# A change to a kernel

A Trainium2 kernel in raw Bass. Each change is traced through the code before it is run; then its result is given, and at the end why.

## The inputs

From the reference program:

~~~python
kernel_name = 'mk_gnn_preln_d2_gnn_r64_512ac5'
~~~

The reference program's inputs, by name, type and shape:

~~~text
x: float32 [100000, 128]
src: int32 [25000]
dst: int32 [25000]
edge_attr_128: float32 [25000, 128]
L0_gnn_msg_W1: float32 [384, 128]
L0_gnn_msg_b1: float32 [128]
L0_gnn_msg_W2: float32 [128, 128]
L0_gnn_msg_b2: float32 [128]
L0_gnn_upd_W1: float32 [256, 128]
L0_gnn_upd_b1: float32 [128]
L0_gnn_upd_W2: float32 [128, 128]
L0_gnn_upd_b2: float32 [128]
L0_gnn_ln_gamma: float32 [128]
L0_gnn_ln_beta: float32 [128]
L1_gnn_u: float32 [64, 128]
L1_gnn_W1a: float32 [256, 256]
L1_gnn_b1a: float32 [256]
L1_gnn_W1b: float32 [256, 128]
L1_gnn_b1b: float32 [128]
L1_gnn_W2a: float32 [384, 256]
L1_gnn_b2a: float32 [256]
L1_gnn_W2b: float32 [256, 128]
L1_gnn_b2b: float32 [128]
~~~

## The kernel

This version passes the check below. Parts that the changes do not touch are left out, as marked.

~~~python
from contextlib import ExitStack
import concourse.bass as bass
from concourse import mybir
F32 = mybir.dt.float32
BF16 = mybir.dt.bfloat16
I32 = mybir.dt.int32
ALU = mybir.AluOpType
ACT = mybir.ActivationFunctionType
P = 128
TILES = 4
GROUP = TILES * P
LN_EPS = 1e-5
NO_ROW = 1 << 20
class At:
    def __init__(self, turn, slot, per):
        self.turn, self.slot, self.per = turn, slot, per
    @staticmethod
    def number(i, per):
        return At(i // per, i % per, per)
    def __add__(self, lag):
        return At(self.turn + (self.slot + lag) // self.per, (self.slot + lag) % self.per, self.per)
    @property
    def index(self):
        return self.turn * self.per + self.slot
    @property
    def done(self):
        return self.turn * self.per + (self.slot + 1)
    def ring(self, n):
        return self.slot % n
    def uses(self, n, each=1):
        return self.turn * (self.per // n * each) + (self.slot // n + 1) * each
    def inside(self, groups):
        return not isinstance(self.turn, int) or 0 <= self.index < groups
    def quarter(self):
        return self.slot % 4, At(self.turn, self.slot // 4, self.per // 4)
def steps(eng, body, first, end, loop_turns, per):
    a, b = loop_turns
    if b > a:
        for i in range(first, a * per):
            body(At.number(i, per))
        with eng.Fori(a, b) as turn:
            for slot in range(per):
                body(At(turn, slot, per))
    for i in range(b * per if b > a else first, end):
        body(At.number(i, per))
def ring_landed(g, n, dmas=1):
    return g.uses(n, 16 * dmas)
def build(nc, x, edge_attr_T, src_cols, dst_cols, next_cols, dst_rows, prev_rows,
          msg_W1, msg_b1, msg_W2, msg_b2, upd_W1, upd_b1, upd_W2, upd_b2, ln_gamma, ln_beta,
          glob_u, W1a, b1a, W1b, b1b, W2a, b2a, W2b, b2b, out):
    n_nodes, D = x.shape
    NG = -(-n_nodes // GROUP)
# ... lines 53 to 60 stand in the diff
    carry_d = nc.dram_tensor("carry_scratch", [3, EG + 1], F32, kind="Internal").ap()
    ctx = ExitStack()
    with ctx:
        def sb(name, shape, dt=F32):
            return ctx.enter_context(nc.sbuf_tensor(name, shape, dt))
        def sem(name):
            return ctx.enter_context(nc.semaphore(name))
        def sems(prefix, names):
            return {n: sem(f"{prefix}_{n}") for n in names.split()}
        def slot_sems(name, n):
            return [sem(f"{name}{k}") for k in range(n)]
        ident = sb("ident", [P, P])
        eps = sb("eps", [P, 1])
        gamma_b = sb("gamma_b", [P, P])
        beta_b = sb("beta_b", [P, P])
        b2b_b = sb("b2b_b", [P, P])
        msg_W1s = sb("msg_W1s", [P, 3, P])
        msg_W2s = sb("msg_W2s", [P, 1, P])
        upd_W1s = sb("upd_W1s", [P, 2, P])
        upd_W2s = sb("upd_W2s", [P, 1, P])
        W1as = sb("W1as", [P, 2, 2 * P])
        W1bs = sb("W1bs", [P, 2, P])
        W2as = sb("W2as", [P, 3, 2 * P])
        W2bs = sb("W2bs", [P, 2, P])
        cols = sb("cols", [P, 10])
        MSG_B1, MSG_B2, UPD_B1, B1A, B1B, B2A, GLOB = 0, 1, 2, 3, 5, 6, 8
        b2a_full = sb("b2a_full", [P, 2])
        ones3 = sb("ones3", [3, P], BF16)
        bias_f = sb("bias_f", [1, 2, P])
        bias_rest = sb("bias_rest", [1, 2, 2, P])
        bias_parts = sb("bias_parts", [1, 3, 2, GROUP], BF16)
        bias_rows = sb("bias_rows", [3, 2, GROUP], BF16)
        UPD_B2, B2B = 0, 1
        dstc = sb("dstc", [P, EG, TILES], I32)
# ... lines 95 to 121 stand in the diff
        b_zT, b_sum, b_agg, b_same, b_rcount = take(2), take(2), take(2), take(2), take(2)
# ... lines 123 to 128 stand in the diff
                    return [sb(f"{name}_{what}{k}", [P, 12, *shape]) for k in range(2)]
                self.stats = two("stats", 6)
                self.both, self.diff, self.sq = two("both"), two("diff"), two("sq")
# ... lines 132 to 134 left out
        bank = [ctx.enter_context(nc.psum_tensor(f"bank{k}", big, F32)) for k in range(8)]
        hT_ps, v0_ps, v1_ps, o_ps, d_ps = bank[0:5]
        a_ps = bank[5:8]
        weights_in, bias_cols_in, edge_lists_in, bias_rows_in = map(
            sem, ("weights_in", "bias_cols_in", "edge_lists_in", "bias_rows_in"))
        ident_ready, const_ready, bias_chain, glob_ready, b2a_ready, norms_clear = map(
            sem, ("ident_ready", "const_ready", "bias_chain", "glob_ready", "b2a_ready", "norms_clear"))
        L = sems("lists", "idx idx_out same count ends_out ends_in carry carry_out carry_in rcount rcount_out")
        N = sems("n", "stats link var sd norms xn hT_ps hT u_ps uT d_ps t that scaled xb x1 "
                      "x1n h1T_ps h1T v0_ps v1_ps v0T v1T o_ps out")
        n_x_in, n_x1_stored, n_out_stored = slot_sems("n_x_in", 4), slot_sems("n_x1_stored", 8), slot_sems("n_out_stored", 2)
# ... lines 146 to 160 stand in the diff
                eng.wait_ge(s, 16 * dmas * len(range(k, groups, len(slots))))
        def first_phase_done(eng):
            eng.wait_ge(N["out"], NG)
            eng.wait_ge(A["new"], EG)
# ... lines 165 to 172 stand in the diff
                    eng.lower_val(count_)
# ... lines 174 to 179 stand in the diff
            rows = t[n_nodes - GROUP:n_nodes, :] if last_group(g) else t[bass.ds(g.index * GROUP, GROUP), :]
            return rows.rearrange("(p j) f -> p (j f)", p=P)
        def edge_rows(t, g):
            return t[bass.ds(g.index * GROUP, GROUP), :].rearrange("(j p) f -> p j f", p=P)
        def tiles(t):
            return t[:, :].rearrange("p (j f) -> p j f", j=TILES)
        def tile(t, j):
            return t[:, j * P:(j + 1) * P]
        def list_row(t, g):
            return t[bass.ds(g.index, 1), :].broadcast_to([P, GROUP])
        def idx_cols(t, g):
            return t[bass.ds(g.index, 1), :, :].rearrange("o p j -> (o p) j")
# ... lines 192 to 234 stand in the diff
                    if (g + -4).inside(NG):
# ... lines 236 to 241 stand in the diff
                    r = f.ring(2)
                    if (f + -2).inside(EG):
                        sp.wait_ge(a_xs_in[r], ring_landed(f + -2, 2, TILES))
                        sp.wait_ge(a_xd_in[r], ring_landed(f + -2, 2, TILES))
                    sp.dma_start(srcidx[r][:, :], idx_cols(src_cols, f)).then_inc(a_idx_in[r], 16)
                    sp.dma_start(dstidx[r][:, :], idx_cols(dst_cols, f)).then_inc(a_idx_in[r], 16)
                f = e
                if q == 1 and f.inside(EG):
                    if (f + -1).inside(EG):
                        sp.wait_ge(A["sum"], (f + -1).done)
                    sp.dma_start(a_same[0][:, :], list_row(same_d, f)).then_inc(a_same_in[0], 16)
                f = e + -2
                if q == 2 and f.inside(EG):
                    sp.wait_ge(A["new"], f.done)
                    sp.dma_start(edge_rows(x1_edge, f), tiles(a_new[0])).then_inc(a_stored[0], 16)
                f = e + 1
                if q == 3 and f.inside(EG):
                    r = f.ring(2)
                    if (f + -2).inside(EG):
                        sp.wait_ge(A["m_ps"], (f + -2).done)
                    sp.dma_start(a_attrT[r][:, :], edge_attr_T[:, bass.ds(f.index * GROUP, GROUP)]).then_inc(a_attr_in[r], 16)
                g = i + -3
                if g.inside(NG):
                    sp.wait_ge(N["x1"], g.done)
                    if last_group(g):
                        p = g + -1
                        sp.wait_ge(n_x1_stored[p.ring(8)], ring_landed(p, 8))
                    sp.dma_start(node_rows(x1, g), n_x1[g.ring(8)][:, :]).then_inc(n_x1_stored[g.ring(8)], 16)
                g = i + -8
                if g.inside(NG):
                    sp.wait_ge(N["out"], g.done)
                    if last_group(g):
# ... lines 274 to 297 stand in the diff
                    if (g + -4).inside(EG):
                        sp.wait_ge(B["xb"], (g + -4).done)
                        sp.wait_ge(B["xdn"], (g + -4).done)
                    sp.dma_start(tiles(b_xd[r]), edge_rows(x1_edge, g)).then_inc(b_xd_in[r], 16)
                g = i + 1
                if g.inside(EG):
# ... lines 304 to 306 left out
                    sp.dma_start(b_attrT[r][:, :], edge_attr_T[:, bass.ds(g.index * GROUP, GROUP)]).then_inc(b_attr_in[r], 16)
                g = i
                if g.inside(EG):
# ... lines 310 to 312 left out
                    sp.dma_start(b_same[r][:, :], list_row(same_d, g)).then_inc(b_same_in[r], 16)
                    sp.dma_start(b_rcount[r][:, :], list_row(rcount_d, g)).then_inc(b_same_in[r], 16)
                    r = g.ring(4)
# ... lines 316 to 322 stand in the diff
        def _(pe):
            def transpose4(ps, src):
                for j in range(TILES):
                    last = pe.transpose(tile(ps, j), tile(src, j), ident[:, :])
# ... lines 327 to 341 left out
            pe.wait_ge(weights_in, 16 * N_WEIGHT_DMAS)
            pe.wait_ge(bias_cols_in, 16 * N_COL_DMAS)
# ... lines 344 to 351 left out
            def step(i):
# ... lines 353 to 414 left out
            def edge_step(i):
# ... lines 416 to 418 left out
                if g.inside(EG):
                    r = g.ring(2)
                    pe.wait_ge(B["sT"], g.done)
                    pe.wait_ge(b_attr_in[r], ring_landed(g, 2))
                    product(m_ps[0], W1as, 0, [(0, b_sT[r]), (1, b_attrT[r])])
                    product(m_ps[1], W1as, 1, [(0, b_sT[r]), (1, b_attrT[r])]).then_inc(B["m_ps"], 1)
                g = i + -1
                if g.inside(EG):
# ... lines 427 to 430 left out
                    product(u_ps[1], W2as, 1, [(0, b_dT[r]), (1, b_agg[r])]).then_inc(B["u_ps"], 1)
                g = i
                if g.inside(EG):
                    r = g.ring(2)
                    pe.wait_ge(B["mT"], g.done)
                    product(z_ps, W1bs, 0, [(0, b_mT[0][r]), (1, b_mT[1][r])]).then_inc(B["z_ps"], 1)
# ... lines 437 to 444 left out
                if g.inside(EG):
                    r = g.ring(2)
                    if (g + -1).inside(EG):
                        pe.wait_ge(B["new"], (g + -1).done)
# ... lines 449 to 455 stand in the diff
            def relu(out_, in_, bias=None):
                if bias is None:
                    return act.activation(out_[:, :], in_[:, :], ACT.Relu)
                return act.activation(out_[:, :], in_[:, :], ACT.Relu, bias=bias)
            def col(k):
                return cols[:, k:k + 1]
            def root(norms, r):
                return act.activation(norms.sd[r][:, :], norms.sumsq[r][:, :], ACT.Sqrt, bias=eps[:, :], scale=1.0 / D)
            def norm(norms, r, stream, dst, src):
                for j in range(TILES):
                    c = stream * TILES + j
# ... lines 467 to 472 stand in the diff
            def step(i):
                q, e = i.quarter()
# ... lines 475 to 481 left out
                if q == 1 and f.inside(EG):
                    act.wait_ge(A["u_ps"], f.done)
                    relu(a_uT[0], a_ps[2], col(UPD_B1)).then_inc(A["uT"], 1)
# ... lines 485 to 489 left out
                if g.inside(NG):
                    act.wait_ge(N["u_ps"], g.done)
                    relu(n_uT[g.ring(2)], v0_ps, col(UPD_B1)).then_inc(N["uT"], 1)
# ... lines 493 to 496 left out
                if g.inside(NG):
                    if (g + -2).inside(NG):
                        act.wait_ge(N["scaled"], (g + -2).done)
                    norm(node_norms, b.ring(2), 1, n_that[g.ring(2)], n_t[g.ring(2)]).then_inc(N["that"], 1)
# ... lines 501 to 539 left out
            def edge_step(i):
# ... lines 541 to 543 left out
                if g.inside(EG):
# ... lines 545 to 547 left out
                    relu(b_mT[1][r], m_ps[1], col(B1A + 1)).then_inc(B["mT"], 1)
# ... lines 549 to 555 left out
                if g.inside(EG):
# ... lines 557 to 560 left out
                    act.activation(b_zT[r][:, :], z_ps[:, :], ACT.Identity, bias=col(B1B)).then_inc(B["zT"], 1)
# ... lines 562 to 566 left out
                if g.inside(EG):
                    r = g.ring(2)
                    act.wait_ge(B["s_ps"], g.done)
                    relu(b_sT[r], ta_ps).then_inc(B["sT"], 1)
# ... lines 571 to 577 stand in the diff
            def stats(norms, r, stream, src):
                for j in range(TILES):
                    last = dve.bn_stats(norms.stats[r][:, stream * TILES + j, :], tile(src, j))
                return last
            def variances(norms, r, link, n):
                s = norms.stats[r]
                dve.tensor_tensor(norms.both[r][:, :], s[:, :, 2], s[:, :, 5], ALU.add)
                dve.tensor_tensor(norms.diff[r][:, :], s[:, :, 1], s[:, :, 4], ALU.subtract).then_inc(link, 1)
                dve.wait_ge(link, 3 * n - 2)
                dve.scalar_tensor_tensor(out=norms.mean[r][:, :], in0=norms.diff[r][:, :], scalar=-0.5, in1=s[:, :, 1],
                                         op0=ALU.mult, op1=ALU.add)
                dve.scalar_tensor_tensor(out=norms.sq[r][:, :], in0=norms.diff[r][:, :], scalar=D / 4.0,
                                         in1=norms.diff[r][:, :], op0=ALU.mult, op1=ALU.mult).then_inc(link, 1)
                dve.wait_ge(link, 3 * n - 1)
                return dve.tensor_tensor(norms.sumsq[r][:, :], norms.sq[r][:, :], norms.both[r][:, :], ALU.add)
            def invert(norms, r, link, n):
                dve.reciprocal(norms.rstd[r][:, :], norms.sd[r][:, :]).then_inc(link, 1)
# ... lines 595 to 610 left out
            dve.memset(zeros_r, 0.0).then_inc(const_ready, 1)
            dve.wait_ge(const_ready, 1)
            dve.wait_ge(bias_cols_in, 16 * N_COL_DMAS)
# ... lines 614 to 617 left out
            for k in range(3):
                for b in range(2):
                    dve.tensor_copy(wide(k)[:, b, :, :],
                                    rests[k][:, b, :].unsqueeze(1).broadcast_to([1, TILES, P])).then_inc(bias_chain, 1)
                n += 2
                dve.wait_ge(bias_chain, n)
                if k < 2:
                    dve.tensor_tensor(rests[k + 1], rests[k], wide(k)[:, :, 0, :], ALU.subtract).then_inc(bias_chain, 1)
                    n += 1
                    dve.wait_ge(bias_chain, n)
            dve.wait_ge(glob_ready, 1)
            dve.tensor_tensor(b2a_full[:, :], bank[0][:, 0:2], cols[:, B2A:B2A + 2], ALU.add).then_inc(b2a_ready, 1)
            dve.wait_ge(edge_lists_in, 64)
            dve.tensor_tensor(samec[:, :, :], dstc[:, :, :], nextc[:, :, :], ALU.is_equal).then_inc(L["idx"], 1)
            dve.wait_ge(L["idx"], 1)
# ... lines 633 to 654 stand in the diff
                if b.inside(NG + 5):
                    dve.wait_ge(N["sd"], b.done)
                    invert(node_norms, b.ring(2), N["link"], b.done).then_inc(N["norms"], 1)
                g = i + 1
                if g.inside(NG):
                    norm(node_norms, b.ring(2), 0, n_xn[g.ring(4)], n_x[g.ring(4)]).then_inc(N["xn"], 1)
# ... lines 661 to 669 left out
                if g.inside(NG):
                    dve.wait_ge(N["o_ps"], g.done)
                    if (g + -2).inside(NG):
                        dve.wait_ge(n_out_stored[g.ring(2)], ring_landed(g + -2, 2))
# ... lines 674 to 699 left out
                if g.inside(NG):
                    dve.wait_ge(N["x1"], g.done)
# ... lines 702 to 711 left out
                if q == 2 and eb.inside(EG):
                    dve.wait_ge(a_xs_in[eb.ring(2)], ring_landed(eb, 2, TILES))
                    stats(edge_norms, eb.ring(2), 0, a_xs[eb.ring(2)])
                    dve.wait_ge(a_xd_in[eb.ring(2)], ring_landed(eb, 2, TILES))
                    stats(edge_norms, eb.ring(2), 1, a_xd[eb.ring(2)]).then_inc(A["stats"], 1)
                f = e + -1
                if q == 3 and f.inside(EG):
                    dve.wait_ge(A["o_ps"], f.done)
                    dve.scalar_tensor_tensor(out=a_t[0][:, :], in0=a_xdn[f.ring(2)][:, :], scalar=0.0,
                                             in1=a_ps[2][:, :], op0=ALU.max, op1=ALU.add).then_inc(A["t"], 1)
                if q == 3 and eb.inside(EG + 2):
                    if f.inside(EG):
                        dve.wait_ge(A["t"], f.done)
                        stats(edge_norms, eb.ring(2), 2, a_t[0]).then_inc(A["t_stats"], 1)
                        dve.wait_ge(A["t_stats"], f.done)
# ... lines 727 to 733 stand in the diff
                if g.inside(EG):
                    r = g.ring(2)
                    dve.wait_ge(b_same_in[r], ring_landed(g, 2, 2))
                    dve.wait_ge(B["zT"], g.done)
                    before = 0.0
                    if (g + -1).inside(EG):
                        dve.wait_ge(B["sum"], (g + -1).done)
                        before = b_sum[1 - r][:, GROUP - 1:GROUP]
                    dve.tensor_tensor_scan(b_sum[r][:, :], b_same[r][:, :], b_zT[r][:, :], before, ALU.mult, ALU.add
                                           ).then_inc(B["sum"], 1)
                    dve.wait_ge(B["sum"], g.done)
                    dve.tensor_tensor(b_agg[r][:, :], b_sum[r][:, :], b_rcount[r][:, :], ALU.mult).then_inc(B["agg"], 1)
                g = i + 1
                if g.inside(EG):
# ... lines 748 to 750 left out
                    norm(edge_norms, r, 0, b_xsn[r], b_xs[g.ring(4)]).then_inc(B["xsn"], 1)
                    norm(edge_norms, r, 1, b_xdn[r], b_xd[g.ring(4)]).then_inc(B["xdn"], 1)
                g = i + 2
                if g.inside(EG):
                    r = g.ring(2)
                    dve.wait_ge(b_src_in[g.ring(4)], ring_landed(g, 4, TILES))
                    stats(edge_norms, r, 0, b_xs[g.ring(4)])
                    dve.wait_ge(b_xd_in[g.ring(4)], ring_landed(g, 4))
# ... lines 759 to 762 left out
                if g.inside(EG):
                    dve.wait_ge(B["o_ps"], g.done)
                    dve.wait_ge(B["xb"], g.done)
                    if (g + -4).inside(EG):
                        dve.wait_ge(b_scattered[g.ring(4)], ring_landed(g + -4, 4, TILES))
# ... lines 768 to 774 stand in the diff
            pool.memset(ident[:, :], 0.0).then_inc(ident_ready, 1)
# ... lines 776 to 784 stand in the diff
                pool.indirect_dma_start(out=tile(dst, j), out_offset=None, in_=table,
                                        in_offset=bass.IndirectOffsetOnAxis(ap=idx[:, j:j + 1], axis=0)
                                        ).then_inc(semaphore, 16)
            def scatter(table, idx, src, semaphore):
                for j in range(TILES):
                    pool.indirect_dma_start(out=table, in_=tile(src, j), in_offset=None,
                                            out_offset=bass.IndirectOffsetOnAxis(ap=idx[:, j:j + 1], axis=0),
                                            bounds_check=n_nodes - 1, oob_is_err=False).then_inc(semaphore, 16)
            def step(i):
                q, e = i.quarter()
                g = i + -2
                if g.inside(NG):
                    s = g.ring(2)
                    pool.wait_ge(N["that"], g.done)
                    over_tiles(n_scaled[s], n_that[s], gamma_b, ALU.mult).then_inc(N["scaled"], 1)
                    pool.wait_ge(N["scaled"], g.done)
# ... lines 801 to 807 stand in the diff
                if f.inside(EG):
                    first = q in (1, 3)
                    if first:
                        waits = [(a_idx_in[r], ring_landed(f, 2, 2))]
                        if (f + -2).inside(EG):
                            waits.append((A["xsn" if q == 1 else "xdn"], (f + -2).done))
                            if q == 3:
                                waits.append((A["xb"], (f + -2).done))
                        wait_all(pool, waits)
                    for j in ((0, 1) if first else (2, 3)):
# ... lines 818 to 821 left out
                if q == 2 and e.inside(EG):
                    pool.wait_ge(a_xd_in[e.ring(2)], ring_landed(e, 2, TILES))
                    if (e + -2).inside(EG):
                        pool.wait_ge(A["new"], (e + -2).done)
                    over_tiles(a_xb[e.ring(2)], a_xd[e.ring(2)], beta_b, ALU.add).then_inc(A["xb"], 1)
                f = e + -2
                if q == 1 and f.inside(EG):
# ... lines 829 to 831 left out
                    over_tiles(a_scaled[0], a_that[0], gamma_b, ALU.mult).then_inc(A["scaled"], 1)
                    pool.wait_ge(A["scaled"], f.done)
                    if (f + -1).inside(EG):
# ... lines 835 to 855 stand in the diff
                    r = g.ring(4)
                    waits = [(b_idx_in[r], ring_landed(g, 4))]
                    if (g + -4).inside(EG):
# ... lines 859 to 865 stand in the diff
                    pool.wait_ge(b_xd_in[r], ring_landed(g, 4))
                    if (g + -4).inside(EG):
                        pool.wait_ge(B["new"], (g + -4).done)
                    over_tiles(b_xb[r], b_xd[r], b2b_b, ALU.add).then_inc(B["xb"], 1)
                g = i + -3
                if g.inside(EG):
# ... lines 872 to 878 stand in the diff
    import concourse.bacc as bacc
    from concourse.bass_utils import run_bass_kernel_spmd
    a = {k: np.ascontiguousarray(v) for k, v in inputs.items()}
    n_edges = a["src"].shape[0]
    groups = -(-n_edges // GROUP)
    pad = groups * GROUP - n_edges
    def padded(v, fill):
        return np.concatenate([v, np.full((pad,) + v.shape[1:], fill, v.dtype)])
    def columns(v):
        return np.ascontiguousarray(v.reshape(groups, TILES, P).transpose(0, 2, 1))
    dst, none = a["dst"], np.full(1, -1, a["dst"].dtype)
# ... lines 890 to 908 left out
~~~

## The check

Each version is built for the chip and then run in the instruction-level simulator with its race detector on. The run must end, and the outputs must be finite and agree with the reference within bounds. A version can fail by a data race, a semaphore race, a deadlock, NaN or inf, wrong values, a read of memory that it has not written, or a refusal by the build. The simulator fills memory that was never written with NaN and refuses most reads of bytes that still belong to an earlier tile.

## Change 1, to the kernel above

~~~diff
--- before.py
+++ after.py
@@ -53,8 +53,12 @@
     EG = src_cols.shape[0]
     n_edges = EG * GROUP
     assert D == P and NG > 12 and EG >= 8
-    x1 = nc.dram_tensor("x1_scratch", [n_nodes, D], F32, kind="Internal").ap()
-    x1_edge = nc.dram_tensor("x1_edge_scratch", [n_edges, D], F32, kind="Internal").ap()
+    x1_table = nc.dram_tensor("x1_scratch", [n_nodes + n_edges, D], F32, kind="Internal").ap()
+    x1, x1_edge = x1_table[0:n_nodes, :], x1_table[n_nodes:n_nodes + n_edges, :]
+    MAP_COLS = -(-n_nodes // P)
+    row_map = nc.dram_tensor("row_map_scratch", [P * MAP_COLS, 1], I32, kind="Internal").ap()
+    edge_row_d = nc.dram_tensor("edge_row_scratch", [EG, P, TILES], I32, kind="Internal").ap()
+    src_row_d = nc.dram_tensor("src_row_scratch", [EG, P, TILES], I32, kind="Internal").ap()
     same_d = nc.dram_tensor("same_scratch", [EG, GROUP], F32, kind="Internal").ap()
     rcount_d = nc.dram_tensor("rcount_scratch", [EG, GROUP], F32, kind="Internal").ap()
     rowidx_d = nc.dram_tensor("rowidx_scratch", [EG, P, TILES], I32, kind="Internal").ap()
@@ -95,27 +99,29 @@
         nextc = sb("nextc", [P, EG, TILES], I32)
         samec = sb("samec", [P, EG, TILES])
         rowidx = sb("rowidx", [P, EG, TILES], I32)
+        edge_row = sb("edge_row", [P, EG, TILES], I32)
+        own_row = sb("own_row", [P, MAP_COLS], I32)
         ends = sb("ends", [1, 2, EG])
         carries = sb("carries", [1, EG + 1])
         carry_in = sb("carry_in", [EG, 1])
         big = [P, GROUP]
         n_taken = [0]
-        room = [sb(f"room{k}", big) for k in range(62)]
+        room = [sb(f"room{k}", big) for k in range(64)]
         def take(n):
             n_taken[0] += n
             return room[n_taken[0] - n:n_taken[0]]
-        (dstr, prevr, samer, ones_r, zeros_r, count, through, count2, count3, rcount) = [
-            room[40 + k][0:EG, :].bitcast(I32) if k < 2 else room[40 + k][0:EG, :] for k in range(10)]
+        dstr, prevr = (sb(w, [EG, GROUP], I32)[:, :] for w in ("dstr", "prevr"))
+        samer, ones_r, zeros_r, count, through, count2, count3, rcount = (
+            sb(w, [EG, GROUP])[:, :] for w in ("samer", "ones_r", "zeros_r", "count", "through", "count2", "count3", "rcount"))
         n_x, n_xn, n_x1 = take(4), take(4), take(8)
         n_out, n_x1n = take(2), take(2)
-        n_t, n_that, n_scaled, n_xb = take(2), take(2), take(2), take(2)
+        n_t, n_that, n_scaled, n_xb = take(2), take(2), take(2), take(4)
         n_hT, n_uT, n_h1T, n_v0T, n_v1T = take(2), take(2), take(2), take(2), take(2)
         a_xs, a_xd, a_xsn, a_xdn, a_xb = take(2), take(2), take(1), take(2), take(2)
         a_attrT, a_sT, a_dT = take(2), take(1), take(2)
         a_mT, a_zT, a_sum, a_uT = take(1), take(1), take(2), take(1)
         a_t, a_that, a_scaled, a_new, a_same = take(1), take(1), take(1), take(1), take(1)
         n_taken[0] = 0
-        p_rows = take(4)
         b_xs, b_xd, b_xb, b_new = take(4), take(4), take(4), take(4)
         b_xsn, b_xdn, b_attrT, b_sT, b_dT = take(2), take(2), take(2), take(2), take(2)
         b_mT, b_uT = [take(2), take(2)], [take(2), take(2)]
@@ -123,6 +129,8 @@
         srcidx = [sb(f"srcidx_{k}", [P, TILES], I32) for k in range(4)]
         dstidx = [sb(f"dstidx_{k}", [P, TILES], I32) for k in range(2)]
         outidx = [sb(f"outidx_{k}", [P, TILES], I32) for k in range(4)]
+        map_idx = [sb(f"map_idx_{k}", [P, TILES], I32) for k in range(2)]
+        map_rows = [sb(f"map_rows_{k}", [P, TILES], I32) for k in range(2)]
         class Norms:
             def __init__(self, name):
                 def two(what, *shape):
@@ -146,15 +154,19 @@
         A = sems("a", "stats t_stats link var sd norms xsn xdn s_ps d_ps sT dT m_ps mT z_ps zT sum u_ps uT o_ps xb t that scaled new")
         a_idx_in, a_xs_in, a_xd_in, a_attr_in = (slot_sems(f"a_{w}_in", 2) for w in ("idx", "xs", "xd", "attr"))
         a_same_in, a_stored = slot_sems("a_same_in", 1), slot_sems("a_stored", 1)
-        p_rows_in, p_scattered = slot_sems("p_rows_in", 4), slot_sems("p_scattered", 4)
+        map_own_ready, map_own_in = sem("map_own_ready"), sem("map_own_in")
+        map_set_in, map_set, map_get_in, map_got, map_stored = (
+            slot_sems(f"map_{w}", 2) for w in ("set_in", "set", "get_in", "got", "stored"))
         B = sems("b", "stats link var sd norms xsn xdn s_ps d_ps sT dT m_ps mT z_ps zT sum agg u_ps uT o_ps xb new")
         b_src_in, b_scattered, b_outidx_in = (slot_sems(f"b_{w}", 4) for w in ("src_in", "scattered", "outidx_in"))
         b_idx_in, b_xd_in, b_attr_in, b_same_in = (slot_sems(f"b_{w}_in", n) for w, n in (("idx", 4), ("xd", 4), ("attr", 2), ("same", 2)))
         N_WEIGHT_DMAS = 11
         N_COL_DMAS = 11
-        A_STEPS = (-8, max(NG + 9, 4 * (EG + 2)))
+        MAP_TURNS = -(-EG // 4)
+        A_STEPS = (-8, max(NG + 9, 4 * (EG + 2), 8 * MAP_TURNS + 2 * (EG + 1)))
         A_LOOP = (2, min((NG - 4) // 8, (EG - 2) // 2))
-        P_STEPS, P_LOOP = (0, EG + 1), (1, EG // 4)
+        SET_STEPS, SET_LOOP = (0, 8 * MAP_TURNS), (2, min(A_LOOP[1], (EG - 1) // 4))
+        GET_STEPS, GET_LOOP = (8 * MAP_TURNS, A_STEPS[1]), (MAP_TURNS + 1, min(A_LOOP[1], MAP_TURNS + (EG - 1) // 4))
         B_STEPS, B_LOOP = (-4, EG + 3), (1, (EG - 4) // 4)
         def all_landed(eng, slots, groups, dmas=1):
             for k, s in enumerate(slots):
@@ -165,8 +177,6 @@
             all_landed(eng, n_x1_stored, NG)
             all_landed(eng, n_out_stored, NG)
             all_landed(eng, a_stored, EG)
-        def patch_done(eng):
-            all_landed(eng, p_scattered, EG, TILES)
         def wait_all(eng, pairs):
             for _, count_ in pairs:
                 if not isinstance(count_, int):
@@ -174,6 +184,9 @@
             eng.wait_ge(ident_ready, 2)
             for semaphore, count_ in pairs:
                 eng.wait_ge(semaphore, count_)
+        NO_LOOP = (0, 0)
+        def map_group(i):
+            return At(i.turn, i.slot // 2, 4)
         def last_group(g):
             return isinstance(g.turn, int) and g.index == NG - 1
         def node_rows(t, g):
@@ -192,43 +205,48 @@
         block = ctx.enter_context(nc.Block())
         @block.sync
         def _(sp):
-            for col, src, k in ((MSG_B1, msg_b1, 1), (MSG_B2, msg_b2, 1), (UPD_B1, upd_b1, 1), (B1A, b1a, 2),
-                                (B1B, b1b, 1), (B2A, b2a, 2), (GLOB, glob_u[0, :], 1)):
-                for h in range(k):
-                    sp.dma_start(cols[:, col + h:col + h + 1],
-                                 src[h * P:(h + 1) * P].rearrange("(p o) -> p o", o=1)).then_inc(bias_cols_in, 16)
-            sp.dma_start(bias_f[:, UPD_B2, :], upd_b2.rearrange("(o f) -> o f", o=1)).then_inc(bias_cols_in, 16)
-            sp.dma_start(bias_f[:, B2B, :], b2b.rearrange("(o f) -> o f", o=1)).then_inc(bias_cols_in, 16)
-            for dst, src in ((gamma_b, ln_gamma), (beta_b, ln_beta), (b2b_b, b2b)):
-                sp.dma_start(dst[:, :], src.rearrange("(o f) -> o f", o=1).broadcast_to([P, P])).then_inc(weights_in, 16)
-            for dst, src in ((msg_W1s, msg_W1), (msg_W2s, msg_W2), (upd_W1s, upd_W1), (upd_W2s, upd_W2),
-                             (W1as, W1a), (W1bs, W1b), (W2as, W2a), (W2bs, W2b)):
-                sp.dma_start(dst[:, :, :], src.rearrange("(k p) n -> p k n", p=P)).then_inc(weights_in, 16)
             sp.dma_start(dstc[:, :, :], dst_cols.rearrange("g p j -> p g j")).then_inc(edge_lists_in, 16)
             sp.dma_start(nextc[:, :, :], next_cols.rearrange("g p j -> p g j")).then_inc(edge_lists_in, 16)
             sp.dma_start(dstr, dst_rows).then_inc(edge_lists_in, 16)
             sp.dma_start(prevr, prev_rows).then_inc(edge_lists_in, 16)
-            sp.wait_ge(bias_chain, 8)
-            for k in range(3):
-                sp.dma_start(bias_rows[k:k + 1, :, :], bias_parts[:, k, :, :]).then_inc(bias_rows_in, 16)
-            sp.wait_ge(L["idx"], 2)
-            sp.dma_start(rowidx_d.rearrange("g p j -> p g j"), rowidx[:, :, :]).then_inc(L["idx_out"], 16)
-            sp.wait_ge(L["same"], 1)
-            sp.dma_start(same_d, samer).then_inc(L["idx_out"], 16)
-            sp.wait_ge(L["count"], 2)
-            sp.dma_start(carry_d[0:1, 0:EG].rearrange("o g -> g o"), count[:, GROUP - 1:GROUP]).then_inc(L["ends_out"], 16)
-            sp.dma_start(carry_d[1:2, 0:EG].rearrange("o g -> g o"), through[:, GROUP - 1:GROUP]).then_inc(L["ends_out"], 16)
-            sp.wait_ge(L["ends_out"], 32)
-            sp.dma_start(ends[:, 0, :], carry_d[0:1, 0:EG]).then_inc(L["ends_in"], 16)
-            sp.dma_start(ends[:, 1, :], carry_d[1:2, 0:EG]).then_inc(L["ends_in"], 16)
-            sp.wait_ge(L["carry"], 2)
-            sp.dma_start(carry_d[2:3, :], carries[:, :]).then_inc(L["carry_out"], 16)
-            sp.wait_ge(L["carry_out"], 16)
-            sp.dma_start(carry_in[:, :], carry_d[2:3, 0:EG].rearrange("o g -> g o")).then_inc(L["carry_in"], 16)
-            sp.wait_ge(L["rcount"], 3)
-            sp.dma_start(rcount_d, rcount).then_inc(L["rcount_out"], 16)
-            sp.wait_ge(L["idx_out"], 32)
-            sp.wait_ge(L["rcount_out"], 16)
+            def bias_loads():
+                for col, src, k in ((MSG_B1, msg_b1, 1), (MSG_B2, msg_b2, 1), (UPD_B1, upd_b1, 1), (B1A, b1a, 2),
+                                    (B1B, b1b, 1), (B2A, b2a, 2), (GLOB, glob_u[0, :], 1)):
+                    for h in range(k):
+                        sp.dma_start(cols[:, col + h:col + h + 1],
+                                     src[h * P:(h + 1) * P].rearrange("(p o) -> p o", o=1)).then_inc(bias_cols_in, 16)
+                sp.dma_start(bias_f[:, UPD_B2, :], upd_b2.rearrange("(o f) -> o f", o=1)).then_inc(bias_cols_in, 16)
+                sp.dma_start(bias_f[:, B2B, :], b2b.rearrange("(o f) -> o f", o=1)).then_inc(bias_cols_in, 16)
+            def list_stores(i):
+                if i == -2:
+                    sp.wait_ge(L["idx"], 2)
+                    sp.dma_start(rowidx_d.rearrange("g p j -> p g j"), rowidx[:, :, :]).then_inc(L["idx_out"], 16)
+                    sp.wait_ge(L["same"], 1)
+                    sp.dma_start(same_d, samer).then_inc(L["idx_out"], 16)
+                    sp.wait_ge(map_own_ready, 2)
+                    sp.dma_start(row_map.rearrange("(p c) o -> p (c o)", p=P), own_row[:, :]).then_inc(map_own_in, 16)
+                    sp.dma_start(edge_row_d.rearrange("g p j -> p g j"), edge_row[:, :, :]).then_inc(L["idx_out"], 16)
+                    sp.wait_ge(bias_chain, 8)
+                    for k in range(3):
+                        sp.dma_start(bias_rows[k:k + 1, :, :], bias_parts[:, k, :, :]).then_inc(bias_rows_in, 16)
+                    sp.wait_ge(L["idx_out"], 48)
+                if i == 2:
+                    sp.wait_ge(L["count"], 2)
+                    sp.dma_start(carry_d[0:1, 0:EG].rearrange("o g -> g o"), count[:, GROUP - 1:GROUP]).then_inc(L["ends_out"], 16)
+                    sp.dma_start(carry_d[1:2, 0:EG].rearrange("o g -> g o"), through[:, GROUP - 1:GROUP]).then_inc(L["ends_out"], 16)
+                if i == 3:
+                    sp.wait_ge(L["ends_out"], 32)
+                    sp.dma_start(ends[:, 0, :], carry_d[0:1, 0:EG]).then_inc(L["ends_in"], 16)
+                    sp.dma_start(ends[:, 1, :], carry_d[1:2, 0:EG]).then_inc(L["ends_in"], 16)
+                if i == 6:
+                    sp.wait_ge(L["carry"], 2)
+                    sp.dma_start(carry_d[2:3, :], carries[:, :]).then_inc(L["carry_out"], 16)
+                if i == 7:
+                    sp.wait_ge(L["carry_out"], 16)
+                    sp.dma_start(carry_in[:, :], carry_d[2:3, 0:EG].rearrange("o g -> g o")).then_inc(L["carry_in"], 16)
+                if i == 10:
+                    sp.wait_ge(L["rcount"], 3)
+                    sp.dma_start(rcount_d, rcount).then_inc(L["rcount_out"], 16)
             def step(i):
                 g = i + 3
                 if g.inside(NG):
@@ -236,6 +254,8 @@
                         sp.wait_ge(N["xb"], (g + -4).done)
                         sp.wait_ge(N["xn"], (g + -4).done)
                     sp.dma_start(n_x[g.ring(4)][:, :], node_rows(x, g)).then_inc(n_x_in[g.ring(4)], 16)
+                if isinstance(i.turn, int):
+                    list_stores(i.index)
                 q, e = i.quarter()
                 f = e + 2
                 if q == 0 and f.inside(EG):
@@ -274,24 +294,45 @@
                         p = g + -1
                         sp.wait_ge(n_out_stored[p.ring(2)], ring_landed(p, 2))
                     sp.dma_start(node_rows(out, g), n_out[g.ring(2)][:, :]).then_inc(n_out_stored[g.ring(2)], 16)
-            steps(sp, step, *A_STEPS, A_LOOP, 8)
-            def patch_step(i):
-                g = i
-                if g.inside(EG):
-                    r = g.ring(4)
-                    if (g + -4).inside(EG):
-                        wait_all(sp, [(p_scattered[r], ring_landed(g + -4, 4, TILES))])
-                    sp.dma_start(tiles(p_rows[r]), edge_rows(x1_edge, g)).then_inc(p_rows_in[r], 16)
-                    sp.dma_start(outidx[r][:, :], idx_cols(rowidx_d, g)).then_inc(p_rows_in[r], 16)
+            def map_set_step(i):
+                step(i)
+                m = map_group(i) + 1
+                if i.slot % 2 == 0 and m.inside(EG):
+                    r = m.ring(2)
+                    if (m + -2).inside(EG):
+                        wait_all(sp, [(map_set[r], ring_landed(m + -2, 2, TILES))])
+                    sp.dma_start(map_idx[r][:, :], idx_cols(rowidx_d, m)).then_inc(map_set_in[r], 16)
+                    sp.dma_start(map_rows[r][:, :], idx_cols(edge_row_d, m)).then_inc(map_set_in[r], 16)
+            def map_get_step(i):
+                step(i)
+                m = map_group(i) + (1 - 4 * MAP_TURNS)
+                if i.slot % 2 == 0 and m.inside(EG):
+                    r = m.ring(2)
+                    if (m + -2).inside(EG):
+                        wait_all(sp, [(map_got[r], ring_landed(m + -2, 2, TILES))])
+                    sp.dma_start(map_idx[r][:, :], idx_cols(src_cols, m)).then_inc(map_get_in[r], 16)
+                m = map_group(i) + (-1 - 4 * MAP_TURNS)
+                if i.slot % 2 == 0 and m.inside(EG):
+                    r = m.ring(2)
+                    wait_all(sp, [(map_got[r], ring_landed(m, 2, TILES))])
+                    sp.dma_start(idx_cols(src_row_d, m), map_rows[r][:, :]).then_inc(map_stored[r], 16)
+            first = SET_STEPS[0] - 2
+            steps(sp, step, A_STEPS[0], first, NO_LOOP, 8)
+            bias_loads()
+            steps(sp, map_set_step, first, SET_STEPS[1], SET_LOOP, 8)
+            all_landed(sp, map_set, EG, TILES)
+            sp.dma_start(map_idx[0][:, :], idx_cols(src_cols, At.number(0, 4))).then_inc(map_get_in[0], 16)
+            steps(sp, map_get_step, *GET_STEPS, GET_LOOP, 8)
             first_phase_done(sp)
-            steps(sp, patch_step, *P_STEPS, P_LOOP, 4)
+            all_landed(sp, map_stored, EG)
+            sp.wait_ge(L["rcount_out"], 16)
             def edge_step(i):
                 g = i + 4
                 if g.inside(EG):
                     r = g.ring(4)
                     if (g + -4).inside(EG):
                         sp.wait_ge(b_src_in[r], ring_landed(g + -4, 4, TILES))
-                    sp.dma_start(srcidx[r][:, :], idx_cols(src_cols, g)).then_inc(b_idx_in[r], 16)
+                    sp.dma_start(srcidx[r][:, :], idx_cols(src_row_d, g)).then_inc(b_idx_in[r], 16)
                 g = i + 3
                 if g.inside(EG):
                     r = g.ring(4)
@@ -316,7 +357,6 @@
                     if (g + -4).inside(EG):
                         sp.wait_ge(b_scattered[r], ring_landed(g + -4, 4, TILES))
                     sp.dma_start(outidx[r][:, :], idx_cols(rowidx_d, g)).then_inc(b_outidx_in[r], 16)
-            patch_done(sp)
             steps(sp, edge_step, *B_STEPS, B_LOOP, 4)
             all_landed(sp, b_scattered, EG, TILES)
         @block.tensor
@@ -449,7 +489,6 @@
                     pe.wait_ge(B["uT"], g.done)
                     rows_product(d_ps, None, [b_uT[0][r], b_uT[1][r]], W2bs).then_inc(B["o_ps"], 1)
             first_phase_done(pe)
-            patch_done(pe)
             steps(pe, edge_step, *B_STEPS, B_LOOP, 4)
         @block.scalar
         def _(act):
@@ -467,6 +506,11 @@
                     last = act.activation(tile(dst, j), tile(src, j), ACT.Identity,
                                           bias=norms.shift[r][:, c:c + 1], scale=norms.rstd[r][:, c:c + 1])
                 return last
+            for dst, src in ((gamma_b, ln_gamma), (beta_b, ln_beta), (b2b_b, b2b)):
+                act.dma_start(dst[:, :], src.rearrange("(o f) -> o f", o=1).broadcast_to([P, P])).then_inc(weights_in, 16)
+            for dst, src in ((upd_W1s, upd_W1), (upd_W2s, upd_W2), (W2as, W2a), (W2bs, W2b),
+                             (msg_W1s, msg_W1), (msg_W2s, msg_W2), (W1as, W1a), (W1bs, W1b)):
+                act.dma_start(dst[:, :, :], src.rearrange("(k p) n -> p k n", p=P)).then_inc(weights_in, 16)
             act.wait_ge(const_ready, 1)
             act.wait_ge(bias_cols_in, 16 * N_COL_DMAS)
             act.wait_ge(b2a_ready, 1)
@@ -571,7 +615,6 @@
                     act.wait_ge(B["d_ps"], g.done)
                     relu(b_dT[r], tb_ps).then_inc(B["dT"], 1)
             first_phase_done(act)
-            patch_done(act)
             steps(act, edge_step, *B_STEPS, B_LOOP, 4)
         @block.vector
         def _(dve):
@@ -633,22 +676,24 @@
             dve.scalar_tensor_tensor(out=rowidx[:, :, :], in0=samec[:, :, :], scalar=float(NO_ROW), in1=dstc[:, :, :],
                                      op0=ALU.mult, op1=ALU.add).then_inc(L["idx"], 1)
             dve.tensor_tensor(samer, dstr, prevr, ALU.is_equal).then_inc(L["same"], 1)
-            dve.wait_ge(L["same"], 1)
-            dve.tensor_tensor_scan(count, samer, ones_r, 0.0, ALU.mult, ALU.add).then_inc(L["count"], 1)
-            dve.tensor_tensor_scan(through, samer, zeros_r, 1.0, ALU.mult, ALU.add).then_inc(L["count"], 1)
-            dve.wait_ge(L["ends_in"], 32)
-            dve.tensor_tensor_scan(carries[:, 1:EG + 1], ends[:, 1, :], ends[:, 0, :], 0.0, ALU.mult, ALU.add
-                                   ).then_inc(L["carry"], 2)
-            dve.wait_ge(L["carry_in"], 16)
-            dve.scalar_tensor_tensor(out=count2, in0=through, scalar=carry_in[:, 0:1], in1=count,
-                                     op0=ALU.mult, op1=ALU.add).then_inc(L["rcount"], 1)
-            dve.wait_ge(L["rcount"], 1)
-            dve.tensor_scalar(count3, count2, 1.0, None, ALU.max).then_inc(L["rcount"], 1)
-            dve.wait_ge(L["rcount"], 2)
-            dve.reciprocal(rcount, count3).then_inc(L["rcount"], 1)
             dve.wait_ge(norms_clear, 4)
-            dve.wait_ge(L["idx_out"], 32)
-            dve.wait_ge(L["rcount_out"], 16)
+            def edge_counts(i):
+                if i == 1:
+                    dve.wait_ge(L["same"], 1)
+                    dve.tensor_tensor_scan(count, samer, ones_r, 0.0, ALU.mult, ALU.add).then_inc(L["count"], 1)
+                    dve.tensor_tensor_scan(through, samer, zeros_r, 1.0, ALU.mult, ALU.add).then_inc(L["count"], 1)
+                if i == 5:
+                    dve.wait_ge(L["ends_in"], 32)
+                    dve.tensor_tensor_scan(carries[:, 1:EG + 1], ends[:, 1, :], ends[:, 0, :], 0.0, ALU.mult, ALU.add
+                                           ).then_inc(L["carry"], 2)
+                if i == 9:
+                    dve.wait_ge(L["carry_in"], 16)
+                    dve.scalar_tensor_tensor(out=count2, in0=through, scalar=carry_in[:, 0:1], in1=count,
+                                             op0=ALU.mult, op1=ALU.add).then_inc(L["rcount"], 1)
+                    dve.wait_ge(L["rcount"], 1)
+                    dve.tensor_scalar(count3, count2, 1.0, None, ALU.max).then_inc(L["rcount"], 1)
+                    dve.wait_ge(L["rcount"], 2)
+                    dve.reciprocal(rcount, count3).then_inc(L["rcount"], 1)
             def step(i):
                 q, e = i.quarter()
                 b = i + 1
@@ -727,7 +772,17 @@
                     if eb.inside(EG):
                         dve.wait_ge(A["stats"], eb.done)
                     variances(edge_norms, eb.ring(2), A["link"], eb.done).then_inc(A["var"], 1)
-            steps(dve, step, *A_STEPS, A_LOOP, 8)
+                g = i
+                if g.inside(NG):
+                    if (g + -4).inside(NG):
+                        dve.wait_ge(N["x1"], (g + -4).done)
+                    dve.tensor_tensor(tiles(n_xb[g.ring(4)]), tiles(n_x[g.ring(4)]), beta_b[:, :].unsqueeze(1).broadcast_to([P, TILES, P]),
+                                      ALU.add).then_inc(N["xb"], 1)
+                if isinstance(i.turn, int):
+                    edge_counts(i.index)
+            steps(dve, step, A_STEPS[0], 0, NO_LOOP, 8)
+            dve.wait_ge(weights_in, 16 * N_WEIGHT_DMAS)
+            steps(dve, step, 0, A_STEPS[1], A_LOOP, 8)
             def edge_step(i):
                 d_ps = bank[3]
                 g = i + -1
@@ -768,7 +823,6 @@
                     dve.tensor_tensor(b_new[g.ring(4)][:, :], d_ps[:, :], b_xb[g.ring(4)][:, :], ALU.add
                                       ).then_inc(B["new"], 1)
             first_phase_done(dve)
-            patch_done(dve)
             steps(dve, edge_step, *B_STEPS, B_LOOP, 4)
         @block.gpsimd
         def _(pool):
@@ -776,9 +830,9 @@
             pool.wait_ge(ident_ready, 1)
             pool.affine_select(out=ident[:, :], in_=ident[:, :], compare_op=ALU.not_equal, fill=1.0, base=0,
                                pattern=[[-1, P]], channel_multiplier=1).then_inc(ident_ready, 1)
-            pool.wait_ge(weights_in, 16 * N_WEIGHT_DMAS)
-            pool.wait_ge(L["idx_out"], 32)
-            pool.wait_ge(L["rcount_out"], 16)
+            pool.iota(own_row[:, :], pattern=[[1, MAP_COLS]], base=0, channel_multiplier=MAP_COLS).then_inc(map_own_ready, 1)
+            pool.iota(edge_row[:, :, :], pattern=[[GROUP, EG], [P, TILES]], base=n_nodes, channel_multiplier=1
+                      ).then_inc(map_own_ready, 1)
             def over_tiles(dst, src, row, op):
                 return pool.tensor_tensor(tiles(dst), tiles(src), row[:, :].unsqueeze(1).broadcast_to([P, TILES, P]), op)
             def gather(dst, table, idx, j, semaphore):
@@ -801,7 +855,8 @@
                     if (g + -8).inside(NG):
                         pool.wait_ge(N["out"], (g + -8).done)
                         pool.wait_ge(n_x1_stored[g.ring(8)], ring_landed(g + -8, 8))
-                    pool.tensor_tensor(n_x1[g.ring(8)][:, :], n_scaled[s][:, :], n_xb[s][:, :], ALU.add
+                    pool.wait_ge(N["xb"], g.done)
+                    pool.tensor_tensor(n_x1[g.ring(8)][:, :], n_scaled[s][:, :], n_xb[g.ring(4)][:, :], ALU.add
                                        ).then_inc(N["x1"], 1)
                 f = e + 2 if q else e + 1
                 r = f.ring(2)
@@ -835,21 +890,38 @@
                         pool.wait_ge(a_stored[0], ring_landed(f + -1, 1))
                     pool.tensor_tensor(a_new[0][:, :], a_scaled[0][:, :], a_xb[f.ring(2)][:, :], ALU.add
                                        ).then_inc(A["new"], 1)
-                g = i
-                if g.inside(NG):
-                    pool.wait_ge(n_x_in[g.ring(4)], ring_landed(g, 4))
-                    if (g + -2).inside(NG):
-                        pool.wait_ge(N["x1"], (g + -2).done)
-                    over_tiles(n_xb[g.ring(2)], n_x[g.ring(4)], beta_b, ALU.add).then_inc(N["xb"], 1)
-            steps(pool, step, *A_STEPS, A_LOOP, 8)
-            def patch_step(i):
-                g = i + -1
-                if g.inside(EG):
-                    r = g.ring(4)
-                    wait_all(pool, [(p_rows_in[r], ring_landed(g, 4, 2))])
-                    scatter(x1, outidx[r], p_rows[r], p_scattered[r])
+            def map_set_step(i):
+                m = map_group(i)
+                r, half = m.ring(2), i.slot % 2
+                if m.inside(EG):
+                    if half == 0:
+                        wait_all(pool, [(map_set_in[r], ring_landed(m, 2, 2))])
+                    for j in (2 * half, 2 * half + 1):
+                        pool.indirect_dma_start(out=row_map, in_=map_rows[r][:, j:j + 1], in_offset=None,
+                                                out_offset=bass.IndirectOffsetOnAxis(ap=map_idx[r][:, j:j + 1], axis=0),
+                                                bounds_check=n_nodes - 1, oob_is_err=False).then_inc(map_set[r], 16)
+                step(i)
+            def map_get_step(i):
+                m = map_group(i) + -4 * MAP_TURNS
+                r, half = m.ring(2), i.slot % 2
+                if m.inside(EG):
+                    if half == 0:
+                        waits = [(map_get_in[r], ring_landed(m, 2))]
+                        if (m + -2).inside(EG):
+                            waits.append((map_stored[r], ring_landed(m + -2, 2)))
+                        wait_all(pool, waits)
+                    for j in (2 * half, 2 * half + 1):
+                        pool.indirect_dma_start(out=map_rows[r][:, j:j + 1], out_offset=None, in_=row_map,
+                                                in_offset=bass.IndirectOffsetOnAxis(ap=map_idx[r][:, j:j + 1], axis=0)
+                                                ).then_inc(map_got[r], 16)
+                step(i)
+            steps(pool, step, A_STEPS[0], 0, NO_LOOP, 8)
+            pool.wait_ge(weights_in, 16 * N_WEIGHT_DMAS)
+            pool.wait_ge(map_own_in, 16)
+            steps(pool, map_set_step, *SET_STEPS, SET_LOOP, 8)
+            all_landed(pool, map_set, EG, TILES)
+            steps(pool, map_get_step, *GET_STEPS, GET_LOOP, 8)
             first_phase_done(pool)
-            steps(pool, patch_step, *P_STEPS, P_LOOP, 4)
             def edge_step(i):
                 g = i + 3
                 if g.inside(EG):
@@ -859,7 +931,7 @@
                         waits.append((B["xsn"], (g + -4).done))
                     wait_all(pool, waits)
                     for j in range(TILES):
-                        gather(b_xs[r], x1, srcidx[r], j, b_src_in[r])
+                        gather(b_xs[r], x1_table, srcidx[r], j, b_src_in[r])
                 g = i + 1
                 if g.inside(EG):
                     r = g.ring(4)
@@ -872,7 +944,6 @@
                     r = g.ring(4)
                     wait_all(pool, [(B["new"], g.done), (b_outidx_in[r], ring_landed(g, 4))])
                     scatter(out, outidx[r], b_new[r], b_scattered[r])
-            patch_done(pool)
             steps(pool, edge_step, *B_STEPS, B_LOOP, 4)
 def kernel(**inputs):
     import numpy as np
~~~

### Trace

1. Hunks in order.
- DRAM: `x1` and `x1_edge` become slices of `x1_table`. New `row_map`, `edge_row_d`, `src_row_d`.
- SBUF: `edge_row`, `own_row`, `map_idx`, `map_rows`. `room` grows 62 to 64, list rows get their own tensors, `n_xb` goes 2 to 4, `p_rows` goes.
- Semaphores: `map_*` replaces `p_*`. `A_STEPS` gains a term in its `max`; `SET_*` and `GET_*` are added.
- sync: setup moves into `bias_loads` and `list_stores`; map loads and stores replace the patch; `srcidx` comes from `src_row_d`.
- tensor, scalar: `patch_done` goes; scalar issues the weight DMAs.
- vector: `edge_counts` is spread over steps; `N["xb"]` moves here.
- gpsimd: two iotas, map scatter and gather, and `b_xs` gathered from `x1_table`.

2. Room count. First phase: 4+4+8=16, `n_out`/`n_x1n` 20, the `n_t` line 2+2+2+4 gives 30, the transposes 40, the `a_xs` line 49, then 54, 59, 64. That equals `range(64)`. The second phase takes 16, 26, 34, then 10, giving 44. SBUF: 64 rooms are 128 KiB, ten list rows 20 KiB, weights and constant rows about 12.5 KiB, bias rows 11 KiB. Five `EG` lists cost 80·EG bytes, at most 10 KiB since `EG` is a partition count. The rest is small, so the sum stays well under the roughly 208 KiB that the Trainium skill gives as usable.

3. Weights and columns. Scalar issues 3+8=11 on `weights_in`; `bias_loads` issues 9+2=11 on `bias_cols_in`. Both match. Scalar issues before its own waits, so no wait blocks them. Sync runs steps -8 to -3 first: x group 0 and index lists 0 and 1 load with no waiting lag inside range. `bias_loads` is reached.

4. Could sync's step -2 block a producer? `list_stores(-2)` waits `L["idx"]` 2, which vector raises after `glob_ready` and the edge lists. `bias_rows_in` is now issued after that wait, where before it needed only `bias_chain` 8. If tensor waited `bias_rows_in` before its glob product, a cycle would arise. Tensor lines 344-351 are left out; the printed part shows only the `weights_in` and `bias_cols_in` waits ahead of them. No printed line forms the cycle, but it remains an uncertainty.

5. Map initialisation. `own_row` is p·MAP_COLS+c, stored through "(p c) o", so entry n holds n. `edge_row` is n_nodes+512g+128j+p, and `edge_rows` places partition p, tile j at 512g+128j+p inside `x1_edge`, which starts at row n_nodes. The values agree. `map_own_ready` 2 means both iotas finished. Sync then stores both; pool waits `map_own_in` 16 before any scatter, and sync waits `idx_out` 48 (rowidx, same, edge_row) before the first map load.

6. Set trips. Sync at i=-2: `map_group` is At(-1,3), plus 1 gives m=0; both loads go to slot 0. i=0 gives m=1. i=2 gives m=2 and waits `map_set[0]` for 64. Pool at i=0 waits `map_set_in[0]` 32 and issues columns 0,1; at i=1 columns 2,3, before `step(1)`. Pool's step 0 needs nothing from sync step 2, so no cycle. Slot reuse: m+2 increments `map_set` only after `map_set_in`, which follows the wait for m, so no two uses mix in one count. Scatter targets are run-end destinations; the rest carry +NO_ROW and `bounds_check` drops them, as in `out`'s scatter.

7. Loop limits. In the set loop the largest m is 4(b-1)+3+1=4b, at most EG-1. In the get loop it is 4(b-MAP_TURNS), also at most EG-1. The smallest get store index at turn MAP_TURNS+1 is 3. The node and edge work is limited by `A_LOOP[1]` in both. Symbolic `inside` is therefore truthful. `list_stores` and `edge_counts` need i up to 10, all before turn 2.

8. Get trips. Both queues drain `map_set`. Sync preloads m=0, so `map_get_in[0]` is 16; at 8·MT it loads m=1. Pool gathers m=0 at 8·MT and 8·MT+1. Sync at 8·MT+2 waits `map_got[0]` 64, loads m=2, then stores m=0. Pool m=2 at 8·MT+4 waits `map_stored[0]` 16 and `map_get_in[0]` 32. The last store, m=EG-1, falls at 8·MT+2EG, and `A_STEPS` ends at 8·MT+2EG+2 or later. `all_landed(sp, map_stored, EG)` precedes the reads of `src_row_d`.

9. `N["xb"]` on vector. It reads `n_x` after vector's earlier `norm` of the same group at i-1 and `beta_b` after `weights_in`. Overwrite of `n_xb` slot g%4 waits `N["x1"]` of g-4, produced at pool step i-2. Pool waits `N["xb"]` g.done before the add. Sync's reload of `n_x` waits xb and xn of g-4, so it waits vector's step i-1. Vector's step i-1 needs x group at most about i+1, loaded at sync step i-2 or earlier; its stats line is left out. A cycle does not show. Both SBUF inputs start at partition 0.

10. Spread lists. Vector 1 feeds sync 2; sync 3 feeds vector 5; vector 5 feeds sync 6; sync 7 feeds vector 9; vector 9 feeds sync 10. Each waits on an earlier step. `rcount_out` is awaited by sync before any `rcount_d` read.

11. Removed `patch_done`. Each engine still runs `first_phase_done`: `N["out"]`, `A["new"]` and all stores landed. Pool itself therefore waits for every x1 and x1_edge store before gathering `x1_table`. `b_*` rooms are filled by queues that have passed it; list tensors and `map_*` no longer alias rooms. `out` is still scattered after `n_out_stored`. The remapped gather gives run-end edge rows or own rows, exactly what `x1` held after the patch.

12. Pool's steps -8 to -1 use no gamma or beta: `g=i-2` and `e` are outside, so the later `weights_in` wait is early enough. The iotas write SBUF int32 with legal patterns.

13. Weighing. The riskiest new access is the gather of `row_map` after concurrent scatters, closed by `all_landed(pool, map_set, EG, TILES)`. The only open place is the hidden tensor setup against the later `bias_rows_in`, a possible deadlock that no printed line supports. The forecast is a pass.

Verdict before the run: it passes the check (chance of passing: 79 in 100).

### Result

The version passed the check.

## Why change 1 passed

A near version failed with a semaphore race:

~~~text
SemaphoreRace: The program ends on core 0 but no engine of the core is ordered after these semaphore increments. Wait for each on core 0 before the program ends (a plain Pool drain also waits for Pool's own DMAs):
  semaphore $120 lists_rcount_out: SP (I-187) (incremented it to 16)
~~~

From that version to this one:

~~~diff
--- before.py
+++ after.py
@@ -167,5 +167,5 @@
         A_LOOP = (2, min((NG - 4) // 8, (EG - 2) // 2))
         SET_STEPS, SET_LOOP = (0, 8 * MAP_TURNS), (2, min(A_LOOP[1], (EG - 1) // 4))
-        GET_STEPS, GET_LOOP = (8 * MAP_TURNS, A_STEPS[1]), (MAP_TURNS + 1, A_LOOP[1])
+        GET_STEPS, GET_LOOP = (8 * MAP_TURNS, A_STEPS[1]), (MAP_TURNS + 1, min(A_LOOP[1], MAP_TURNS + (EG - 1) // 4))
         B_STEPS, B_LOOP = (-4, EG + 3), (1, (EG - 4) // 4)
         def all_landed(eng, slots, groups, dmas=1):
@@ -326,4 +326,5 @@
             first_phase_done(sp)
             all_landed(sp, map_stored, EG)
+            sp.wait_ge(L["rcount_out"], 16)
             def edge_step(i):
                 g = i + 4
~~~

The change moves the `rcount` store out of setup. Before it, sync ended setup with `sp.wait_ge(L["rcount_out"], 16)`, and vector and Pool waited on it too. All three waits are deleted, and the store `sp.dma_start(rcount_d, rcount).then_inc(L["rcount_out"], 16)` now sits under `if i == 10:` in `list_stores`. The single wait left stands after `all_landed(sp, map_stored, EG)`.

The near version lacks that line, and its message names exactly this semaphore: `lists_rcount_out`, incremented by SP to 16, with no engine ordered after it before the program ends. The rule comes from the message: before the program ends, some engine of the core must be ordered after each such increment (a plain Pool drain also waits for Pool's own DMAs).

The line also carries data. Sync later loads `b_rcount` from `rcount_d` with `list_row(rcount_d, g)`; the Trainium skill says that a DMA's read is not ordered after an earlier DMA's write, even on one queue, and that a reader must wait for the first DMA's semaphore. The simulator reported the end-of-program fault; its message reports no stale `rcount_d` read.

The other differing line bounds `GET_LOOP` by `MAP_TURNS + (EG - 1) // 4`, so a symbolic turn never loads map group `EG` or beyond. The message does not concern it.

On a chip. No chip run of this version is shown, and a pass in the simulator leaves that open.

The trace in hindsight. The forecast was right. Step 10 decided it: "`rcount_out` is awaited by sync before any `rcount_d` read" names the protecting wait, though only as a data order; the need to wait before the program ends was not raised. Step 7 recounts correctly: with last turn b-1, the get load reaches 4(b-MAP_TURNS), at most EG-1.

Step 12's "Pool's steps -8 to -1 use no gamma or beta: `g=i-2` and `e` are outside" holds: at i=-1, the last of them, g is -3 and e is -1.

Step 4 left tensor's hidden setup open; the pass settles that doubt about deadlock in the simulator. Step 9 rested partly on a left-out stats line.

To carry over. When a setup DMA is moved into a later step and its old waits are deleted, list each semaphore it increments and find a remaining full-count wait before the first reader and before the program ends.
